# A change to a kernel

A Trainium2 kernel in raw Bass. Each change is traced through the code before it is run; then its result is given, and at the end why.

## The reference

~~~python
import numpy as np
import jax
import jax.numpy as jnp
def _softmax(x, axis=-1):
    return jax.nn.softmax(x, axis=axis)
def _gelu(x):
    return jax.nn.gelu(x, approximate=True)
def _silu(x):
    return jax.nn.silu(x)
def _sigmoid(x):
    return jax.nn.sigmoid(x)
def _layernorm(x, axis=-1, eps=1e-05):
    m = jnp.mean(x, axis=axis, keepdims=True)
    v = jnp.var(x, axis=axis, keepdims=True)
    return (x - m) / jnp.sqrt(v + eps)
def _scatter_add(tgt, idx, src, axis=0):
    return tgt.at[idx].add(src)
def _segment_sum(src, seg, n):
    return jax.ops.segment_sum(src, seg, n)
kernel_name = 'mk_recurrent_d1_jaxref_r4_cfdb0b'
def setup_inputs(seed: int=0):
    np.random.seed(seed)
    _w = jnp.asarray
    def _L0_attn_setup():
        import jax, jax.numpy as jnp
        import numpy as np
        B, T, D, H = (4, 512, 256, 16)
        HD = D // H
        def l2_norm(x, eps=1e-12):
            return x / jnp.maximum(jnp.linalg.norm(x, axis=-1, keepdims=True), eps)
        key = jax.random.key(seed)
        ks = jax.random.split(key, 11)
        std = 0.02
        w = lambda k, shape: jax.random.normal(k, shape, jnp.float32) * std
        return dict(x=jax.random.normal(ks[0], (B, T, D), jnp.float32), Wq=w(ks[1], (D, D)), Wk=w(ks[2], (D, D)), Wv=w(ks[3], (D, D)), Wgamma=w(ks[4], (D, H)), Wf1=w(ks[5], (D, HD)), Wf2=w(ks[6], (HD, D)), Wog1=w(ks[7], (D, HD)), Wog2=w(ks[8], (HD, D)), norm_w=jnp.ones((D,), jnp.float32), Wo=w(ks[9], (D, D)))
    _L0_attn_in = _L0_attn_setup()
    def _L0_ffn_setup():
        import jax, jax.numpy as jnp
        import numpy as np
        B, S, D = (2, 512, 256)
        E, K, DFF = (8, 2, 4 * 256)
        EPS_GATE = 1e-08
        EPS_LN = 1e-05
        key = jax.random.key(seed)
        ks = jax.random.split(key, 4)
        scaled = lambda k, shape, fan: jax.random.normal(k, shape, jnp.float32) / np.sqrt(fan).astype(np.float32)
        return {'x': jax.random.normal(ks[0], (B, S, D), jnp.float32), 'Wg': scaled(ks[1], (D, E), D), 'bg': jnp.zeros((E,), jnp.float32), 'W1': scaled(ks[2], (E, D, DFF), D), 'b1': jnp.zeros((E, DFF), jnp.float32), 'W2': scaled(ks[3], (E, DFF, D), DFF), 'b2': jnp.zeros((E, D), jnp.float32), 'gamma': jnp.ones((D,), jnp.float32), 'beta': jnp.zeros((D,), jnp.float32)}
    _L0_ffn_in = _L0_ffn_setup()
    _d = {'L0_attn_x': _L0_attn_in['x'], 'L0_attn_Wq': _L0_attn_in['Wq'], 'L0_attn_Wk': _L0_attn_in['Wk'], 'L0_attn_Wv': _L0_attn_in['Wv'], 'L0_attn_Wgamma': _L0_attn_in['Wgamma'], 'L0_attn_Wf1': _L0_attn_in['Wf1'], 'L0_attn_Wf2': _L0_attn_in['Wf2'], 'L0_attn_Wog1': _L0_attn_in['Wog1'], 'L0_attn_Wog2': _L0_attn_in['Wog2'], 'L0_attn_norm_w': _L0_attn_in['norm_w'], 'L0_attn_Wo': _L0_attn_in['Wo'], 'L0_ffn_Wg': _L0_ffn_in['Wg'], 'L0_ffn_bg': _L0_ffn_in['bg'], 'L0_ffn_W1': _L0_ffn_in['W1'], 'L0_ffn_b1': _L0_ffn_in['b1'], 'L0_ffn_W2': _L0_ffn_in['W2'], 'L0_ffn_b2': _L0_ffn_in['b2'], 'L0_ffn_gamma': _L0_ffn_in['gamma'], 'L0_ffn_beta': _L0_ffn_in['beta']}
    _x0 = _d['L0_attn_x']
    _d['L0_attn_x'] = jax.random.normal(jax.random.fold_in(jax.random.key(seed), 1), (8, 512, 256), dtype=_x0.dtype)
    del _x0
    return _d
def reference(L0_attn_x, L0_attn_Wq, L0_attn_Wk, L0_attn_Wv, L0_attn_Wgamma, L0_attn_Wf1, L0_attn_Wf2, L0_attn_Wog1, L0_attn_Wog2, L0_attn_norm_w, L0_attn_Wo, L0_ffn_Wg, L0_ffn_bg, L0_ffn_W1, L0_ffn_b1, L0_ffn_W2, L0_ffn_b2, L0_ffn_gamma, L0_ffn_beta):
    def _L0_attn_ref(x, Wq, Wk, Wv, Wgamma, Wf1, Wf2, Wog1, Wog2, norm_w, Wo):
        import jax, jax.numpy as jnp
        import numpy as np
        B, T, D, H = (4, 512, 256, 16)
        HD = D // H
        def l2_norm(x, eps=1e-12):
            return x / jnp.maximum(jnp.linalg.norm(x, axis=-1, keepdims=True), eps)
        b, n, d = x.shape
        q = jax.nn.silu(x @ Wq)
        k = jax.nn.silu(x @ Wk)
        v = x @ Wv
        log_f = jax.nn.log_sigmoid(x @ Wf1 @ Wf2)
        gamma = -jax.nn.sigmoid(x @ Wgamma)
        q = q.reshape(b, n, H, HD)
        k = l2_norm(k.reshape(b, n, H, HD))
        v = v.reshape(b, n, H, HD)
        gk = log_f.reshape(b, n, H, HD)
        a = k * gamma[..., None] * jnp.exp(gk)
        def step(S, inp):
            qt, kt, vt, at, gkt = inp
            S = S * jnp.exp(gkt)[..., None]
            sab = jnp.einsum('bhk,bhkv->bhv', at, S)
            S = S + kt[..., None] * (sab[..., None, :] + vt[..., None, :])
            ot = jnp.einsum('bhk,bhkv->bhv', qt, S)
            return (S, ot)
        seq = tuple((jnp.moveaxis(t, 1, 0) for t in (q, k, v, a, gk)))
        S0 = jnp.zeros((b, H, HD, HD), x.dtype)
        _, o = jax.lax.scan(step, S0, seq)
        o = jnp.moveaxis(o, 0, 1).reshape(b, n, d)
        o = o * jax.nn.sigmoid(x @ Wog1 @ Wog2)
        mu = o.mean(-1, keepdims=True)
        var = ((o - mu) ** 2).mean(-1, keepdims=True)
        o = (o - mu) * jax.lax.rsqrt(var + 1e-05) * norm_w
        return o @ Wo
    def _L0_ffn_ref(x, Wg, bg, W1, b1, W2, b2, gamma, beta):
        import jax, jax.numpy as jnp
        import numpy as np
        B, S, D = (2, 512, 256)
        E, K, DFF = (8, 2, 4 * 256)
        EPS_GATE = 1e-08
        EPS_LN = 1e-05
        b, s, d = x.shape
        xf = x.reshape(-1, d)
        T = xf.shape[0]
        num_experts = Wg.shape[1]
        logits = xf @ Wg + bg
        w = jax.nn.softmax(logits, axis=-1)
        top_w, top_idx = jax.lax.top_k(w, K)
        top_w = top_w / (top_w.sum(axis=-1, keepdims=True) + EPS_GATE)
        cw = jnp.zeros((T, num_experts), xf.dtype).at[jnp.arange(T)[:, None], top_idx].add(top_w)
        out = jnp.zeros_like(xf)
        for e in range(num_experts):
            h = jax.nn.gelu(xf @ W1[e] + b1[e], approximate=False)
            y = h @ W2[e] + b2[e]
            out = out + cw[:, e:e + 1] * y
        mu = out.mean(axis=-1, keepdims=True)
        var = out.var(axis=-1, keepdims=True)
        out = (out - mu) / jnp.sqrt(var + EPS_LN) * gamma + beta
        return out.reshape(b, s, d)
    x = L0_attn_x
    xn = _layernorm(x, axis=-1)
    s = _L0_attn_ref(xn, L0_attn_Wq, L0_attn_Wk, L0_attn_Wv, L0_attn_Wgamma, L0_attn_Wf1, L0_attn_Wf2, L0_attn_Wog1, L0_attn_Wog2, L0_attn_norm_w, L0_attn_Wo)
    g = _silu(_L0_ffn_ref(xn, L0_ffn_Wg, L0_ffn_bg, L0_ffn_W1, L0_ffn_b1, L0_ffn_W2, L0_ffn_b2, L0_ffn_gamma, L0_ffn_beta))
    x = x + s * g
    return x
_drawn_inputs = setup_inputs
def setup_inputs(seed=0):
    import zlib
    import numpy as np
    out = dict(_drawn_inputs(seed))
    spreads = {'L0_attn_norm_w': (1.0, 0.2),
     'L0_ffn_bg': (0.0, 0.1),
     'L0_ffn_b1': (0.0, 0.365),
     'L0_ffn_b2': (0.0, 0.1),
     'L0_ffn_gamma': (1.0, 0.2),
     'L0_ffn_beta': (0.0, 0.404)}
    factors = {'L0_attn_Wgamma': 8.0,
     'L0_attn_Wf1': 8.0,
     'L0_attn_Wf2': 8.0,
     'L0_attn_Wog1': 8.0,
     'L0_attn_Wog2': 8.0}
    for name, (base, spread) in spreads.items():
        noise = np.random.default_rng([zlib.crc32(name.encode()), seed]).standard_normal(out[name].shape)
        drawn = base * np.exp(spread * noise) if base else spread * noise
        out[name] = jnp.asarray(drawn.astype(out[name].dtype))
    for name, factor in factors.items():
        out[name] = (out[name] * factor).astype(out[name].dtype)
    return out
~~~

## The kernel

This version passes the check below. Parts that the changes do not touch are left out, as marked.

~~~python
from contextlib import ExitStack
import concourse.bass as bass
from concourse import mybir
F32 = mybir.dt.float32
ALU = mybir.AluOpType
ACT = mybir.ActivationFunctionType
AX = mybir.AxisListType
P = 128
B, T, D = 8, 512, 256
H, HD = 16, 16
E, DFF = 8, 1024
KC = D // P
FC = DFF // P
NT = B * T // P
NTB = T // P
REC = 5 * HD
A_, F_, K_, Q_, V_ = (HD * n for n in range(5))
MT = 256
MH = MT // P
NM = (2 * B * T - E) // MT + E
RING = 16
NP = RING // 2
NCH = T // RING
ROW = HD + 1
PREP = 8
CHAIN = 10
EPS = 1e-5
ZR = 3
ZP = NM * MT // NT // ZR
RS = 4
OB = 6
SL = 4
FR = 16
XW = D + 1
HEAD = 4
WOVEN = NCH - 4
LAG = 5
STATS = ((0, 4), (4, 8), (8, 16), (16, 24), (24, 32))
NORMS = tuple((q, q + 4) for q in range(0, NT - 4, 4)) + ((NT - 4, NT - 1), (NT - 1, NT))
GM = 8
def build(nc, x, wq, wk, wv, wgamma, wf1, wf2, wog1, wog2, norm_w, wo,
          wg, bg, w1, b1, w2, b2, gamma, beta, out):
    ctx = ExitStack()
    with ctx:
        def sb(name, shape):
            return ctx.enter_context(nc.sbuf_tensor(name, shape, F32))
        def ps(name, shape):
            return ctx.enter_context(nc.psum_tensor(name, shape, F32))
        def sem(name):
            return ctx.enter_context(nc.semaphore(name))
        rec_d = nc.dram_tensor("rec_d", [NCH, RING, B, H, REC], F32, kind="Internal").ap()
        xs_d = nc.dram_tensor("xs_d", [NM * MT, XW], F32, kind="Internal").ap()
        y_d = nc.dram_tensor("y_d", [NM * MT, D], F32, kind="Internal").ap()
        og_d = nc.dram_tensor("og_d", [NT, P, D], F32, kind="Internal").ap()
        o_d = nc.dram_tensor("o_d", [NCH, RING, B, D], F32, kind="Internal").ap()
        x_acc = sb("x_acc", [P, NT, XW])
        ident = sb("ident", [P, P])
        tri = sb("tri", [P, P])
        ones = sb("ones", [P, P])
        zero = sb("zero", [ZP, ZR * XW])
        w_kq = sb("w_kq", [P, KC, 2 * D])
        w_vgg = sb("w_vgg", [P, KC, D + H + E])
        w_low = sb("w_low", [P, KC, 2 * HD])
        w_up = sb("w_up", [2 * HD, 2 * D])
        wo_sb = sb("wo_sb", [P, KC, D])
        nw = sb("nw", [P, KC])
        wts = sb("wts", [P, 2 * 2 * KC * DFF])
        w1_sb = [wts[:, 2 * n * KC * DFF:(2 * n + 1) * KC * DFF].rearrange("p (c n) -> p c n", c=KC) for n in range(2)]
        w2_sb = [wts[:, (2 * n + 1) * KC * DFF:(2 * n + 2) * KC * DFF].rearrange("p (m n) -> p m n", m=FC)
                 for n in range(2)]
        b1_rows = sb("b1_rows", [E * FC, P])
        b1_sb = sb("b1_sb", [P, E * FC])
        b2_sb = sb("b2_sb", [1, E, D])
        bg_bc = sb("bg_bc", [P, E])
        gam_bc = sb("gam_bc", [P, D])
        bet_bc = sb("bet_bc", [P, D])
        stats = sb("stats", [P, NT, 6])
        nmean = sb("nmean", [P, NT])
        var = sb("var", [P, NT])
        rstd = sb("rstd", [P, NT])
        shift = sb("shift", [P, NT])
# ... lines 82 to 85 left out
        gs = sb("gs", [P, 6, NT])
        down8 = sb("down8", [P, E])
        xTs = [sb(f"xTs{n}", [P, KC, P]) for n in range(2)]
        t1 = [sb(f"t1_{n}", [2 * HD, P]) for n in range(2)]
# ... lines 90 to 93 left out
        f2 = work[:, o1 + 4 * D:o1 + 6 * D].rearrange("p (u n) -> p u n", u=2)
        ogs = work[:, o1 + 6 * D:o1 + 10 * D].rearrange("p (u n) -> p u n", u=RS)
        ksq = work[:, o1 + 10 * D:o1 + 11 * D]
        ss = sb("ss", [P, 2, H])
        ssm = sb("ssm", [P, 2, H])
        rinv = sb("rinv", [P, 2, H])
        gam = sb("gam", [P, 2, H])
        hT = work[:, 0:FC * MT].rearrange("p (m t) -> p m t", m=FC)
        o2 = FC * MT
        xg = [work[:, o2 + n * MH * XW:o2 + (n + 1) * MH * XW].rearrange("p (s d) -> p s d", s=MH) for n in range(2)]
        o3 = o2 + 2 * MH * XW
        ysb = [work[:, o3 + n * MH * D:o3 + (n + 1) * MH * D].rearrange("p (s d) -> p s d", s=MH) for n in range(2)]
        xgT = sb("xgT", [P, KC, MT])
        thr = sb("thr", [P, B * T // MT])
        tidx = sb("tidx", [P, NM])
        tot = sb("tot", [P, NT, E])
        cum = sb("cum", [P, NT, E])
        cmp16 = sb("cmp16", [P, E, B * T // MT])
        nte = sb("nte", [P, 3, E])
        cmpt = sb("cmpt", [P, NM, E - 1])
        etab_f = sb("etab_f", [P, NM])
        etab = ctx.enter_context(nc.sbuf_tensor("etab", [P, NM], mybir.dt.int32))
        slot = sb("slot", [P, NT, 2])
        idx = ctx.enter_context(nc.sbuf_tensor("idx", [P, 2 * NT], mybir.dt.uint32))
        ysum = sb("ysum", [P, NT])
        ynm = sb("ynm", [P, NT])
        ysq = sb("ysq", [P, NT])
        yrs = sb("yrs", [P, NT])
        ysh = sb("ysh", [P, NT])
        junk = sb("junk", [P, 2, D])
        szg = sb("szg", [P, SL, D])
        rbh = sb("rbh", [P, 2, RING, REC])
        state = sb("state", [P, 2, HD, HD])
        decayed = sb("decayed", [P, HD, HD])
        prod_a = sb("prod_a", [P, NP, 2, HD, ROW])
        prod_q = sb("prod_q", [P, 2, 2, HD, ROW])
        outer = sb("outer", [P, 2, HD, HD])
        ubuf = sb("ubuf", [P, 2, 2, HD])
        cross = sb("cross", [P, 2, NP, HD])
        pair = sb("pair", [P, 2, NP])
        obh = sb("obh", [P, OB, RING, HD])
        psA = [ps(f"psA{n}", [P, 512]) for n in range(2)]
        psB = [ps(f"psB{n}", [P, 512]) for n in range(2)]
# ... lines 137 to 166 left out
        s_f = sem("s_f")
        s_og = sem("s_og")
        s_f2 = sem("s_f2")
        s_kq = sem("s_kq")
        s_ksq = sem("s_ksq")
        s_ss = sem("s_ss")
        s_ssm = sem("s_ssm")
        s_fg = sem("s_fg")
        s_ng = sem("s_ng")
        s_kn = sem("s_kn")
        s_lg = sem("s_lg")
        s_rec = sem("s_rec")
        s_recd = [sem(f"s_recd{n}") for n in range(RS)]
        s_ogd = [sem(f"s_ogd{n}") for n in range(RS)]
        s_gt = sem("s_gt")
        s_exp = sem("s_exp")
        s_dG = sem("s_dG")
        s_sel = sem("s_sel")
        s_cnt = sem("s_cnt")
        s_slot = sem("s_slot")
        s_zero = sem("s_zero")
        s_gate1 = sem("s_gate1")
        s_idx = sem("s_idx")
        s_sc = sem("s_sc")
        s_b1t = sem("s_b1t")
        s_b1 = sem("s_b1")
        s_w1d = [sem(f"s_w1d{n}") for n in range(2)]
        s_w2d = [sem(f"s_w2d{n}") for n in range(2)]
        s_xg = [sem(f"s_xg{n}") for n in range(2)]
        s_xgT = sem("s_xgT")
        s_xgs = sem("s_xgs")
        s_yd = [sem(f"s_yd{n}") for n in range(2)]
        s_h = sem("s_h")
        s_hb = sem("s_hb")
        s_y = sem("s_y")
        s_ys = sem("s_ys")
        s_first = [sem(f"s_first{n}") for n in range(2)]
        s_both = [sem(f"s_both{n}") for n in range(2)]
        s_sum = sem("s_sum")
        s_ynm = sem("s_ynm")
        s_sq = sem("s_sq")
        s_yp = sem("s_yp")
        s_yr = sem("s_yr")
# ... lines 210 to 221 left out
        s_fl = [sem(f"s_fl{n}") for n in range(SL)]
        s_mul = sem("s_mul")
        s_fb = sem("s_fb")
        s_fs = sem("s_fs")
        s_fv = sem("s_fv")
        s_fp = sem("s_fp")
        s_fr = sem("s_fr")
        s_on = sem("s_on")
        s_oT = sem("s_oT")
        s_oTs = sem("s_oTs")
        s_s = sem("s_s")
        s_sgm = sem("s_sgm")
        s_xl = [sem(f"s_xl{n}") for n in range(SL)]
        s_res = sem("s_res")
        s_out = [sem(f"s_out{n}") for n in range(SL)]
        x_v = x.rearrange("b (n t) d -> n b t d", t=RING)
        out_v = out.rearrange("b (n t) d -> n b t d", t=RING)
        rec_w = rec_d.rearrange("n t b h c -> n b t (h c)")
        rec_r = rec_d.rearrange("n t b h c -> n (b h) t c")
        o_w = o_d.rearrange("n t b (h v) -> n (b h) t v", v=HD)
        o_r = o_d.rearrange("n t b d -> n b t d")
        xs_z = xs_d.rearrange("(n p r) d -> n p (r d)", p=ZP, r=ZR)
        xs_v = xs_d.rearrange("(t s p) d -> t p s d", s=MH, p=P)
        y_v = y_d.rearrange("(t s p) d -> t p s d", s=MH, p=P)
        w1_v = w1.rearrange("e (c p) n -> e p c n", p=P)
        w2_v = w2.rearrange("e (m p) n -> e p m n", p=P)
        N_W, N_C = 10, 7
        block = ctx.enter_context(nc.Block())
        def per_tile(eng, step, s=2):
            for n in range(s):
                step(n, n, True, False)
            with eng.Fori(1, NT // s - 1) as turn:
                for u in range(s):
                    step(turn * s + u, u, False, False)
            for n in range(NT - s, NT):
                step(n, n % s, False, True)
        @block.sync
        def _(sp):
            def load_x(g):
                for n in range(*STATS[g]):
                    sp.dma_start(x_acc[:, n, 0:D], x_v[n]).then_inc(s_x[g], 16)
            load_x(0)
            for n, w in enumerate((wf1, wog1)):
# ... lines 265 to 283 left out
            def spill(n):
                u4 = n % RS
                sp.wait_ge(s_og, n + 1)
                sp.dma_start(og_d[n], ogs[:, u4, :]).then_inc(s_ogd[u4], 16)
                sp.wait_ge(s_rec, n + 1)
                sp.wait_ge(s_f, n + 1)
                sp.wait_ge(s_v, n + 1)
                sp.dma_start(rec_w[n], rec[:, u4, :, :].rearrange("p h c -> p (h c)")).then_inc(s_recd[u4], 16)
            def load_chunk(c, u):
                sp.dma_start(rbh[:, u, :, :], rec_r[c]).then_inc(s_rb[u], 16)
            def store_chunk(c):
                sp.dma_start(o_w[c], obh[:, c % OB, :, :]).then_inc(s_od[c % OB], 16)
            def next_chunk(c):
                sp.wait_ge(s_o, (c + 1) * NP)
                sp.wait_ge(s_recd[(c + 2) % RS], 16 * ((c + 2) // RS + 1))
                load_chunk(c + 2, c % 2)
            for n in range(NT):
                spill(n)
                if n < 2:
                    sp.wait_ge(s_recd[n % RS], 16)
                    load_chunk(n, n)
                sp.dma_start(xs_z[n], zero[:, :]).then_inc(s_zero, 16)
                done, at = divmod(n - HEAD + 1, NP)
                if at == 0 and done > 0:
                    next_chunk(done - 1)
            for c in range(3):
                store_chunk(c)
            for c in range(3, WOVEN - 1):
                next_chunk(c)
                store_chunk(c)
            for u in range(2):
                sp.wait_ge(s_yd[u], 16 * ((NM + 1 - u) // 2))
            for u in range(RS):
                sp.wait_ge(s_ogd[u], 16 * (NT // RS))
            def fetch(n):
                sp.wait_ge(s_od[n % OB], 16 * (n // OB + 1))
                if n >= FR:
                    sp.wait_ge(s_oT, n - FR + 1)
                if n >= SL:
                    sp.wait_ge(s_mul, n - SL + 1)
                sp.dma_start(f_on[:, n % FR, :], o_r[n]).then_inc(s_fl[n % SL], 16)
                sp.dma_start(fog[:, n % SL, :], og_d[n]).then_inc(s_fl[n % SL], 16)
            def fetch_x(n):
                if n >= SL:
                    sp.wait_ge(s_out[n % SL], 16 * (n // SL))
                sp.dma_start(fx[:, n % SL, :], x_v[n]).then_inc(s_xl[n % SL], 16)
            def store(n):
                sp.wait_ge(s_res, n + 1)
                sp.dma_start(out_v[n], fx[:, n % SL, :]).then_inc(s_out[n % SL], 16)
# ... lines 333 to 357 left out
        def _(pool):
            pool.memset(w_up[:, :], 0.0).then_inc(s_pool0, 1)
            pool.memset(zero[:, :], 0.0).then_inc(s_pool0, 1)
            pool.memset(ident[:, :], 0.0).then_inc(s_id, 1)
            pool.memset(tri[:, :], 1.0).then_inc(s_id, 1)
            pool.memset(ones[:, :], 1.0).then_inc(s_id, 1)
            pool.memset(neghalf[:, :], -0.5).then_inc(s_id, 1)
            for row, first, step in ((down8, E, -1), (thr, 0, MT), (tidx, 0, 1)):
                pool.iota(row[:, :], [[step, row.shape[1]]], base=first, channel_multiplier=0,
                          allow_small_or_imprecise_dtypes=True).then_inc(s_id, 1)
            pool.wait_ge(s_id, 7)
# ... lines 369 to 372 left out
            def scales(g):
                lo, hi = STATS[g]
                pool.wait_ge(s_var, g + 1)
                pool.tensor_tensor(rstd[:, lo:hi], var[:, lo:hi], neghalf[:, lo:hi], ALU.pow).then_inc(s_pr, 1)
                pool.wait_ge(s_pr, g + 1)
                pool.tensor_tensor(shift[:, lo:hi], nmean[:, lo:hi], rstd[:, lo:hi], ALU.mult).then_inc(s_rstd, hi - lo)
            def factors(n, u, first, last):
                pool.wait_ge(s_f2, n + 1)
                pool.wait_ge(s_gam, n + 1)
                pool.tensor_tensor(f2[:, u, :].rearrange("p (h c) -> p h c", h=H), f2[:, u, :].rearrange("p (h c) -> p h c", h=H),
                                   gam[:, u, :].unsqueeze(2).broadcast_to([P, H, HD]), ALU.mult).then_inc(s_fg, 1)
                pool.wait_ge(s_ss, n + 1)
                pool.tensor_scalar(ssm[:, u, :], ss[:, u, :], 1e-24, None, ALU.max).then_inc(s_ssm, 1)
                pool.wait_ge(s_ssm, n + 1)
                if not first:
                    pool.wait_ge(s_kn, n - 1)
                pool.tensor_tensor(rinv[:, u, :], ssm[:, u, :], neghalf[:, 0:H], ALU.pow).then_inc(s_ng, 1)
            scales(0)
            scales(1)
            for n in range(3):
                factors(n, n % 2, n < 2, False)
                scales(n + 2)
            for n in range(3, NT):
                factors(n, n % 2, False, False)
            pool.wait_ge(s_zero, 16 * NT)
            pool.wait_ge(s_slot, 2)
            pool.wait_ge(s_xn, NT)
            pool.wait_ge(s_gate1, 1)
            pool.tensor_copy(idx[:, :], slot[:, :, :].rearrange("p t c -> p (t c)")).then_inc(s_idx, 1)
            pool.wait_ge(s_idx, 1)
            def scatter(n, c):
                pool.indirect_dma_start(xs_d, bass.IndirectOffsetOnAxis(idx[:, 2 * n + c:2 * n + c + 1], 0),
                                        x_acc[:, n, :], None).then_inc(s_sc, 16)
            for n in range(NT):
                scatter(n, 0)
            pool.wait_ge(s_sc, 16 * NT)
            pool.tensor_copy(x_acc[:, :, D], gs[:, 4, :]).then_inc(s_idx, 1)
            pool.wait_ge(s_idx, 2)
            for n in range(NT):
                scatter(n, 1)
            pool.wait_ge(s_sc, 32 * NT)
            for u in range(2):
                pool.wait_ge(s_yd[u], 16 * ((NM + 1 - u) // 2))
            def gather_first(g):
                for n in range(g * GM, (g + 1) * GM):
                    pool.indirect_dma_start(x_acc[:, n, 0:D], None, y_d,
                                            bass.IndirectOffsetOnAxis(idx[:, 2 * n:2 * n + 1], 0)).then_inc(s_first[g % 2], 16)
            def gather_second(g):
                pool.wait_ge(s_first[g % 2], 16 * GM * (g // 2 + 1))
                for n in range(g * GM, (g + 1) * GM):
                    pool.indirect_dma_start(x_acc[:, n, 0:D], None, y_d,
                                            bass.IndirectOffsetOnAxis(idx[:, 2 * n + 1:2 * n + 2], 0),
                                            compute_op=ALU.add).then_inc(s_both[g % 2], 16)
            def spreads(g):
                lo, hi = g * GM, (g + 1) * GM
                pool.wait_ge(s_sq, hi)
                pool.tensor_scalar(ysq[:, lo:hi], ysq[:, lo:hi], 1.0 / D, EPS, ALU.mult, ALU.add).then_inc(s_yp, 1)
                pool.wait_ge(s_yp, 2 * g + 1)
                pool.tensor_tensor(yrs[:, lo:hi], ysq[:, lo:hi], neghalf[:, lo:hi], ALU.pow).then_inc(s_yp, 1)
                pool.wait_ge(s_yp, 2 * g + 2)
                pool.wait_ge(s_ynm, g + 1)
                pool.tensor_tensor(ysh[:, lo:hi], ynm[:, lo:hi], yrs[:, lo:hi], ALU.mult).then_inc(s_yr, 1)
            def affine(n):
                pool.wait_ge(s_yn, n + 1)
                pool.tensor_tensor(x_acc[:, n, 0:D], x_acc[:, n, 0:D], gam_bc[:, :], ALU.mult).then_inc(s_zm, 1)
                pool.wait_ge(s_zm, n + 1)
                pool.tensor_tensor(x_acc[:, n, 0:D], x_acc[:, n, 0:D], bet_bc[:, :], ALU.add).then_inc(s_z, 1)
            def gate(n):
                pool.wait_ge(s_sz, n + 1)
                pool.tensor_tensor(x_acc[:, n, 0:D], x_acc[:, n, 0:D], szg[:, n % SL, :], ALU.mult).then_inc(s_g2, 1)
# ... lines 443 to 460 left out
            def out_scales(q):
                lo, hi = NORMS[q]
                pool.wait_ge(s_fv, q + 1)
                pool.tensor_tensor(rstd[:, lo:hi], var[:, lo:hi], neghalf[:, lo:hi], ALU.pow).then_inc(s_fp, 1)
                pool.wait_ge(s_fp, q + 1)
                pool.tensor_tensor(shift[:, lo:hi], nmean[:, lo:hi], rstd[:, lo:hi], ALU.mult).then_inc(s_fr, hi - lo)
            def sum_up(n):
                pool.wait_ge(s_xl[n % SL], 16 * (n // SL + 1))
                pool.wait_ge(s_sgm, n + 1)
                pool.tensor_tensor(fx[:, n % SL, :], fx[:, n % SL, :], f_sg[:, n % SL, :], ALU.add).then_inc(s_res, 1)
            for s in range((NCH - WOVEN) * NP):
                for q, (lo, hi) in enumerate(NORMS):
# ... lines 473 to 481 left out
        def _(act):
            def normal(n):
                act.wait_ge(s_rstd, n + 1)
                act.activation(x_acc[:, n, 0:D], x_acc[:, n, 0:D], ACT.Identity, bias=shift[:, bass.ds(n, 1)],
                               scale=rstd[:, bass.ds(n, 1)]).then_inc(s_xn, 1)
            def turned(n, u, first):
                act.wait_ge(s_T, n + 1)
                if not first:
                    act.wait_ge(s_L, n - 1)
                    act.wait_ge(s_Bp, n - 1)
                act.activation(xTs[u][:, :, :], psT[u][:, 0:D].rearrange("p (c t) -> p c t", c=KC), ACT.Copy)\
                    .then_inc(s_xTs, 1)
            def heads(row):
                return row.rearrange("p (h c) -> p h c", h=H)
            def silus(n, u4, first, last):
                u = u4 % 2
                first, last, no_record = first and u4 < 2, last and u4 >= RS - 2, first
                if not last:
                    normal(n + 2)
                act.wait_ge(s_L, n + 1)
                if not first:
                    act.wait_ge(s_Fp, n - 1)
                act.activation(t1[u][:, :], psT[u][0:2 * HD, D:D + P], ACT.Copy).then_inc(s_t1, 1)
                if not (last and u == 1):
                    turned(n + 1, (u + 1) % 2, first and u == 0)
                act.wait_ge(s_A, n + 1)
# ... lines 508 to 545 left out
            def expert_of(t):
                return act.value_load(etab[0:1, bass.ds(t, 1)], min_val=0, max_val=E - 1)
            def load_w1(e, v):
                act.dma_start(w1_sb[v][:, :, :], w1_v[e]).then_inc(s_w1d[v], 16)
            def load_w2(e, v):
                act.dma_start(w2_sb[v][:, :, :], w2_v[e]).then_inc(s_w2d[v], 16)
            def load_rows(t, v):
                act.dma_start(xg[v][:, :, :], xs_v[t]).then_inc(s_xg[v], 16)
            def turn_rows(t, v):
                act.wait_ge(s_xgT, t + 1)
                act.activation(xgT[:, :, :], psT[v][:, :].rearrange("p (c t) -> p c t", c=KC), ACT.Copy).then_inc(s_xgs, 1)
            def expert_tile(t, v, first, last):
                e = act.value_load(etab[0:1, bass.ds(t, 1)], min_val=0, max_val=E - 1)
                for m in range(FC):
                    act.wait_ge(s_h, t * FC + (m + 1))
                    act.activation(hT[:, m, :], ph[m % 4][:, 0:MT], ACT.Gelu,
                                   bias=b1_sb[:, bass.ds(e * FC + m, 1)]).then_inc(s_hb, 1)
                if last == 0:
                    later = expert_of(t + 2)
# ... lines 565 to 567 left out
                for q in range(MH):
                    act.wait_ge(s_y, t * MH + (q + 1))
                    if not first:
                        act.wait_ge(s_yd[v], (t // 2) * 16)
                    act.activation(ysb[v][:, q, :], psF[q][:, 0:D], ACT.Copy, scale=xg[v][:, q, D:D + 1]).then_inc(s_ys, 1)
                if last == 0:
                    load_w2(later, v)
                act.wait_ge(s_ys, t * MH + (MH + 2))
                if last == 0:
                    load_rows(t + 2, v)
# ... lines 578 to 633 left out
        def _(pe):
            def turn(n, u, first):
                pe.wait_ge(s_xn, n + 1)
                if not first:
                    pe.wait_ge(s_t1, n - 1)
                for c in range(KC):
                    mm = pe.transpose(psT[u][:, c * P:(c + 1) * P], x_acc[:, n, c * P:(c + 1) * P], ident[:, :])
                mm.then_inc(s_T, 1)
            def project(n, u, first, last):
                if not (last and u == 1):
                    turn(n + 1, (u + 1) % 2, first and u == 0)
# ... lines 645 to 679 left out
            def turn_rows(t, v, nth):
                pe.wait_ge(s_xg[v], nth * 16 + 16)
                for c in range(KC):
                    for q in range(MH):
                        mm = pe.transpose(psT[v][:, c * MT + q * P:c * MT + (q + 1) * P],
                                          xg[v][:, q, c * P:(c + 1) * P], ident[:, :])
                mm.then_inc(s_xgT, 1)
            def expert_tile(t, v, nth, last):
                pe.wait_ge(s_w1d[v], nth * 16 + 16)
                pe.wait_ge(s_w2d[v], nth * 16 + 16)
# ... lines 690 to 699 left out
                for q in range(MH):
                    pe.wait_ge(s_ys, t * MH + (q + 1))
                    for m in range(FC):
                        if q == 0:
# ... lines 704 to 728 left out
        def _(dve):
            def spread(lo, hi, count, at):
                st = stats[:, lo:hi, :]
                n = hi - lo
                me, mo, ve, vo = st[:, :, 1], st[:, :, 4], st[:, :, 2], st[:, :, 5]
                dve.tensor_tensor(lt[:, 1, 0:n], me, mo, ALU.subtract).then_inc(count, 1)
                dve.tensor_tensor(lt[:, 0, 0:n], me, mo, ALU.add).then_inc(count, 1)
                dve.tensor_tensor(lt[:, 2, 0:n], ve, vo, ALU.add).then_inc(count, 1)
                dve.wait_ge(count, at + 1)
                dve.scalar_tensor_tensor(out=lt[:, 1, 0:n], in0=lt[:, 1, 0:n], scalar=D / 4.0, in1=lt[:, 1, 0:n],
                                         op0=ALU.mult, op1=ALU.mult).then_inc(count, 1)
                dve.wait_ge(count, at + 2)
                dve.tensor_scalar(nmean[:, lo:hi], lt[:, 0, 0:n], -0.5, None, ALU.mult).then_inc(count, 1)
                dve.wait_ge(count, at + 4)
                dve.tensor_tensor(lt[:, 2, 0:n], lt[:, 2, 0:n], lt[:, 1, 0:n], ALU.add).then_inc(count, 1)
                dve.wait_ge(count, at + 6)
            def in_stats(g):
                lo, hi = STATS[g]
                dve.wait_ge(s_x[g], 16 * (hi - lo))
                for n in range(lo, hi):
                    dve.bn_stats(stats[:, n, :], x_acc[:, n, 0:D]).then_inc(s_st, 1)
                dve.wait_ge(s_st, hi)
                spread(lo, hi, s_stc, 6 * g)
                dve.tensor_scalar(var[:, lo:hi], lt[:, 2, 0:hi - lo], 1.0 / D, EPS, ALU.mult, ALU.add).then_inc(s_var, 1)
            def heads(row):
                return row.rearrange("p (h c) -> p h c", h=H)
            def sides(row):
                return row.rearrange("p (s h c) -> p h s c", s=2, h=H)
            def silu(n):
                u, u4 = n % 2, n % RS
                dve.wait_ge(s_sg, n + 1)
                if n >= RS:
                    dve.wait_ge(s_recd[u4], (n // RS) * 16)
                dve.tensor_tensor(rec[:, u4, :, K_:K_ + 2 * HD].rearrange("p h (s c) -> p h s c", s=2), sides(psA[u][:, :]),
                                  sides(sg[:, u, :]), ALU.mult).then_inc(s_kq, 1)
            def square_sums(n):
                u = n % 2
                dve.wait_ge(s_v, n + 1)
                dve.tensor_tensor(logits[:, n, :], psB[u][:, D + H:D + H + E], bg_bc[:, :], ALU.add).then_inc(s_lg, 1)
                dve.wait_ge(s_ksq, n + 1)
                if n >= 2:
                    dve.wait_ge(s_ssm, n - 1)
                dve.tensor_reduce(ss[:, u, :], heads(ksq), AX.X, ALU.add).then_inc(s_ss, 1)
            def scale_k(n):
                u, u4 = n % 2, n % RS
                dve.wait_ge(s_ng, n + 1)
                dve.tensor_tensor(rec[:, u4, :, K_:K_ + HD], rec[:, u4, :, K_:K_ + HD],
                                  rinv[:, u, :].unsqueeze(2).broadcast_to([P, H, HD]), ALU.mult).then_inc(s_kn, 1)
            def scale_a(n):
                u, u4 = n % 2, n % RS
                dve.wait_ge(s_kn, n + 1)
                dve.wait_ge(s_fg, n + 1)
                dve.scalar_tensor_tensor(out=rec[:, u4, :, A_:A_ + HD], in0=rec[:, u4, :, K_:K_ + HD], scalar=-1.0,
                                         in1=heads(f2[:, u, :]), op0=ALU.mult, op1=ALU.mult).then_inc(s_rec, 1)
            def route():
                wide = [P, NT, E]
                def over_e(v):
                    return gs[:, v, :].unsqueeze(2).broadcast_to(wide)
                rank = down8[:, :].unsqueeze(1).broadcast_to(wide)
                done = [0]
                def link(ins):
                    ins.then_inc(s_dG, 1)
                    done[0] += 1
                    dve.wait_ge(s_dG, done[0])
                ex, pr, m1, rest_, m2 = (gw[:, i, :, :] for i in range(5))
                dve.wait_ge(s_lg, NT)
                dve.wait_ge(s_id, 9)
                link(dve.tensor_reduce(gs[:, 0, :], logits[:, :, :], AX.X, ALU.max))
                dve.tensor_tensor(ex, logits[:, :, :], over_e(0), ALU.subtract).then_inc(s_gt, 1)
                dve.wait_ge(s_exp, 1)
                link(dve.tensor_reduce(gs[:, 1, :], ex, AX.X, ALU.add))
                link(dve.reciprocal(gs[:, 1, :], gs[:, 1, :]))
                link(dve.tensor_tensor(pr, ex, over_e(1), ALU.mult))
                def largest(values, top, at, mask):
                    link(dve.tensor_reduce(gs[:, top, :], values, AX.X, ALU.max))
                    link(dve.tensor_tensor(mask, values, over_e(top), ALU.is_equal))
                    link(dve.tensor_tensor(mask, mask, rank, ALU.mult))
                    link(dve.tensor_reduce(gs[:, at, :], mask, AX.X, ALU.max))
                    link(dve.tensor_tensor(mask, rank, over_e(at), ALU.is_equal))
                largest(pr, 2, 3, m1)
                link(dve.scalar_tensor_tensor(out=rest_.rearrange("p t e -> p (t e)"), in0=m1.rearrange("p t e -> p (t e)"),
                                              scalar=-2.0, in1=pr.rearrange("p t e -> p (t e)"), op0=ALU.mult, op1=ALU.add))
                largest(rest_, 4, 5, m2)
                dve.tensor_tensor(sel.rearrange("p (t e) -> p t e", e=E), m1, m2, ALU.add).then_inc(s_sel, 1)
                link(dve.tensor_tensor(gs[:, 0, :], gs[:, 2, :], gs[:, 4, :], ALU.add))
                link(dve.tensor_scalar(gs[:, 0, :], gs[:, 0, :], 1e-8, None, ALU.add))
                link(dve.reciprocal(gs[:, 0, :], gs[:, 0, :]))
                link(dve.tensor_tensor(gs[:, 4, :], gs[:, 4, :], gs[:, 0, :], ALU.mult))
                dve.wait_ge(s_xn, NT)
                dve.tensor_tensor(x_acc[:, :, D], gs[:, 2, :], gs[:, 0, :], ALU.mult).then_inc(s_gate1, 1)
                dve.wait_ge(s_cnt, 2)
                link(dve.tensor_copy(tot[:, :, :], psT[1][:, 0:NT * E].rearrange("p (t e) -> p t e", e=E)))
                for e in range(E):
                    link(dve.tensor_tensor_scan(cum[:, :, e], ones[:, 0:NT], tot[:, :, e], 0.0, ALU.mult, ALU.add))
                link(dve.tensor_tensor(cmp16[:, :, :], cum[:, NT - 1, :].unsqueeze(2).broadcast_to([P, E, B * T // MT]),
                                       thr[:, :].unsqueeze(1).broadcast_to([P, E, B * T // MT]), ALU.is_gt))
                link(dve.tensor_reduce(nte[:, 0, :], cmp16[:, :, :], AX.X, ALU.add))
                link(dve.tensor_tensor_scan(nte[:, 1, :], ones[:, 0:E], nte[:, 0, :], 0.0, ALU.mult, ALU.add))
                link(dve.tensor_tensor(nte[:, 2, :], nte[:, 1, :], nte[:, 0, :], ALU.subtract))
                link(dve.tensor_scalar(nte[:, 2, :], nte[:, 2, :], float(MT), None, ALU.mult))
                link(dve.tensor_tensor(cum[:, :, :], cum[:, :, :], tot[:, :, :], ALU.subtract))
                link(dve.tensor_tensor(cum[:, :, :], cum[:, :, :], psT[0][:, 0:NT * E].rearrange("p (t e) -> p t e", e=E), ALU.add))
                link(dve.tensor_tensor(cum[:, :, :], cum[:, :, :], nte[:, 2, :].unsqueeze(1).broadcast_to(wide), ALU.add))
                for c, mask in enumerate((m1, m2)):
                    link(dve.tensor_tensor(mask, mask, cum[:, :, :], ALU.mult))
                    link(dve.tensor_reduce(slot[:, :, c], mask, AX.X, ALU.add))
                across = [P, NM, E - 1]
                link(dve.tensor_tensor(cmpt[:, :, :], tidx[:, :].unsqueeze(2).broadcast_to(across),
                                       nte[:, 1, 0:E - 1].unsqueeze(1).broadcast_to(across), ALU.is_ge))
                link(dve.tensor_reduce(etab_f[:, :], cmpt[:, :, :], AX.X, ALU.add))
                dve.tensor_copy(etab[:, :], etab_f[:, :]).then_inc(s_slot, 2)
            def gate_o(n):
                dve.wait_ge(s_fl[n % SL], 32 * (n // SL + 1))
                dve.tensor_tensor(f_on[:, n % FR, :], f_on[:, n % FR, :], fog[:, n % SL, :], ALU.mult).then_inc(s_mul, 1)
            def out_stats(n):
                dve.wait_ge(s_mul, n + 1)
                dve.bn_stats(stats[:, n, :], f_on[:, n % FR, :]).then_inc(s_fb, 1)
            def out_spread(q):
                lo, hi = NORMS[q]
                dve.wait_ge(s_fb, hi)
                spread(lo, hi, s_fs, 6 * q)
                dve.tensor_scalar(var[:, lo:hi], lt[:, 2, 0:hi - lo], 1.0 / D, EPS, ALU.mult, ALU.add).then_inc(s_fv, 1)
            def gated(n):
                dve.wait_ge(s_s, n + 1)
                dve.wait_ge(s_g2, n + 1)
                if n >= SL:
                    dve.wait_ge(s_res, n - SL + 1)
                dve.tensor_tensor(f_sg[:, n % SL, :], psA[n % 2][:, 0:D], x_acc[:, n, 0:D], ALU.mult).then_inc(s_sgm, 1)
            def prepare(c, u):
# ... lines 858 to 867 left out
                dve.tensor_tensor(k1, k1, f2_, ALU.mult).then_inc(s_prep, 1)
                dve.tensor_reduce(pair[:, :, :], cross[:, :, :, :], AX.X, ALU.add).then_inc(s_prep, 1)
                dve.wait_ge(s_prep, c * PREP + 6)
                dve.tensor_tensor(f2_, f1, f2_, ALU.mult).then_inc(s_prep, 1)
                dve.wait_ge(s_prep, c * PREP + PREP)
            def over_k(row):
                return row.unsqueeze(2).broadcast_to([P, HD, HD])
            def over_v(row):
                return row.unsqueeze(1).broadcast_to([P, HD, HD])
            def read_second(g, n, par, u):
                dve.tensor_tensor(prod_q[:, 1 - par, 1, :, 0:HD], state[:, par, :, :], over_v(rbh[:, u, 2 * n + 1, Q_:Q_ + HD]),
                                  ALU.mult).then_inc(s_q2, 1)
            def output(g, n, par, v):
                dve.wait_ge(s_q2, g)
                dve.tensor_reduce(obh[:, v, 2 * n:2 * n + 2, :], prod_q[:, 1 - par, :, :, :], AX.X, ALU.add).then_inc(s_o, 1)
            def two_steps(g, n, u, before, stored, tile=None, out_tile=None):
                par = n % 2
                old, new = state[:, par, :, :], state[:, 1 - par, :, :]
                u1, u2 = ubuf[:, par, 0, :], ubuf[:, par, 1, :]
                done = g * CHAIN + 1
                if tile is not None and tile < NT:
                    silu(tile)
                if out_tile is not None and out_tile < NT - 1:
                    gate_o(out_tile)
                dve.wait_ge(s_chain, done)
# ... lines 893 to 896 left out
                dve.wait_ge(s_chain, done + 1)
                dve.tensor_reduce(ubuf[:, par, :, :], prod_a[:, n, :, :, :], AX.X, ALU.add).then_inc(s_chain, 1)
                if before:
                    read_second(g, before[0], par, before[1])
                dve.wait_ge(s_chain, done + 3)
                dve.scalar_tensor_tensor(out=u2, in0=u1, scalar=pair[:, 0, n:n + 1], in1=u2, op0=ALU.mult, op1=ALU.add)\
                    .then_inc(s_chain, 1)
                dve.tensor_tensor(outer[:, 0, :, :], over_v(rbh[:, u, 2 * n, K_:K_ + HD]), over_k(u1), ALU.mult).then_inc(s_chain, 1)
                dve.tensor_scalar(prod_q[:, par, 0, :, HD], u1, pair[:, 1, n:n + 1], None, ALU.mult).then_inc(s_chain, 1)
                dve.wait_ge(s_chain, done + 4)
                dve.tensor_tensor(outer[:, 1, :, :], over_v(rbh[:, u, 2 * n + 1, K_:K_ + HD]), over_k(u2), ALU.mult)\
                    .then_inc(s_chain, 1)
                if tile is not None:
                    scale_k(tile - 1)
                    if tile < NT:
                        square_sums(tile)
                dve.wait_ge(s_chain, done + 5)
                dve.tensor_tensor(decayed[:, :, :], decayed[:, :, :], outer[:, 0, :, :], ALU.add).then_inc(s_chain, 1)
                dve.tensor_tensor(prod_q[:, par, 0, :, 0:HD], old, over_v(rbh[:, u, 2 * n, Q_:Q_ + HD]), ALU.mult).then_inc(s_chain, 1)
                if tile is not None:
                    scale_a(tile - 1)
                if out_tile is not None and out_tile < NT - 1:
                    out_stats(out_tile)
                dve.wait_ge(s_chain, done + 8)
                dve.tensor_tensor(new, decayed[:, :, :], outer[:, 1, :, :], ALU.add).then_inc(s_chain, 1)
                if out_tile is not None and out_tile >= LAG:
                    gated(out_tile - LAG)
                if before:
# ... lines 925 to 927 left out
                for q, (lo, hi) in enumerate(NORMS):
                    if out_tile is not None and out_tile == hi - 1 and hi < NT:
                        out_spread(q)
            def chunk(c, u, slots=None, outs=None):
                dve.wait_ge(s_rb[u], c // 2 * 16 + 16)
                prepare(c, u)
                for n in range(NP):
                    before = (n - 1, u) if n else (NP - 1, 1 - u)
                    if slots is not None and slots + n == NT + 1:
                        route()
                    two_steps(c * NP + n, n, u, before if c or n else None,
                              (s_od[c % OB], c // OB * 16) if n == 1 and c >= OB else None,
                              slots + n if slots is not None and slots + n <= NT else None,
                              outs + n if outs is not None else None)
# ... lines 942 to 967 left out
_INS = ['L0_attn_x', 'L0_attn_Wq', 'L0_attn_Wk', 'L0_attn_Wv', 'L0_attn_Wgamma', 'L0_attn_Wf1', 'L0_attn_Wf2',
        'L0_attn_Wog1', 'L0_attn_Wog2', 'L0_attn_norm_w', 'L0_attn_Wo', 'L0_ffn_Wg', 'L0_ffn_bg', 'L0_ffn_W1',
        'L0_ffn_b1', 'L0_ffn_W2', 'L0_ffn_b2', 'L0_ffn_gamma', 'L0_ffn_beta']
_OUTS = [((B, T, D), 'float32')]
def kernel(**inputs):
# ... lines 973 to 978 left out
    for name in _INS:
        a = _np.ascontiguousarray(inputs[name])
        arrays[f"in_{name}_dram"] = a
        args.append(nc.dram_tensor(f"in_{name}_dram", a.shape, _mybir.dt.from_np(a.dtype), kind="ExternalInput").ap())
    for i, (shape, dtype) in enumerate(_OUTS):
        dt = _mybir.dt.from_np(_np.dtype(dtype))
        args.append(nc.dram_tensor(f"out_{i}_dram", shape, dt, kind="ExternalOutput").ap())
# ... lines 986 to 990 left out
~~~

## The check

Each version is built for the chip and then run in the instruction-level simulator with its race detector on. The run must end, and the outputs must be finite and agree with the reference within bounds. A version can fail by a data race, a semaphore race, a deadlock, NaN or inf, wrong values, a read of memory that it has not written, or a refusal by the build. The simulator fills memory that was never written with NaN and refuses most reads of bytes that still belong to an earlier tile.

## Change 1, to the kernel above

~~~diff
--- before.py
+++ after.py
@@ -49,7 +49,7 @@
         def sem(name):
             return ctx.enter_context(nc.semaphore(name))
         rec_d = nc.dram_tensor("rec_d", [NCH, RING, B, H, REC], F32, kind="Internal").ap()
-        xs_d = nc.dram_tensor("xs_d", [NM * MT, XW], F32, kind="Internal").ap()
+        xs_d = nc.dram_tensor("xs_d", [(NM + 1) * MT, XW], F32, kind="Internal").ap()
         y_d = nc.dram_tensor("y_d", [NM * MT, D], F32, kind="Internal").ap()
         og_d = nc.dram_tensor("og_d", [NT, P, D], F32, kind="Internal").ap()
         o_d = nc.dram_tensor("o_d", [NCH, RING, B, D], F32, kind="Internal").ap()
@@ -57,7 +57,7 @@
         ident = sb("ident", [P, P])
         tri = sb("tri", [P, P])
         ones = sb("ones", [P, P])
-        zero = sb("zero", [ZP, ZR * XW])
+        zero = sb("zero", [P, MH * XW])
         w_kq = sb("w_kq", [P, KC, 2 * D])
         w_vgg = sb("w_vgg", [P, KC, D + H + E])
         w_low = sb("w_low", [P, KC, 2 * HD])
@@ -112,6 +112,8 @@
         nte = sb("nte", [P, 3, E])
         cmpt = sb("cmpt", [P, NM, E - 1])
         etab_f = sb("etab_f", [P, NM])
+        pad_f = sb("pad_f", [P, E])
+        ptab = ctx.enter_context(nc.sbuf_tensor("ptab", [P, E], mybir.dt.int32))
         etab = ctx.enter_context(nc.sbuf_tensor("etab", [P, NM], mybir.dt.int32))
         slot = sb("slot", [P, NT, 2])
         idx = ctx.enter_context(nc.sbuf_tensor("idx", [P, 2 * NT], mybir.dt.uint32))
@@ -185,6 +187,7 @@
         s_cnt = sem("s_cnt")
         s_slot = sem("s_slot")
         s_zero = sem("s_zero")
+        s_ptab = sem("s_ptab")
         s_gate1 = sem("s_gate1")
         s_idx = sem("s_idx")
         s_sc = sem("s_sc")
@@ -240,7 +243,6 @@
         rec_r = rec_d.rearrange("n t b h c -> n (b h) t c")
         o_w = o_d.rearrange("n t b (h v) -> n (b h) t v", v=HD)
         o_r = o_d.rearrange("n t b d -> n b t d")
-        xs_z = xs_d.rearrange("(n p r) d -> n p (r d)", p=ZP, r=ZR)
         xs_v = xs_d.rearrange("(t s p) d -> t p s d", s=MH, p=P)
         y_v = y_d.rearrange("(t s p) d -> t p s d", s=MH, p=P)
         w1_v = w1.rearrange("e (c p) n -> e p c n", p=P)
@@ -302,10 +304,13 @@
                 if n < 2:
                     sp.wait_ge(s_recd[n % RS], 16)
                     load_chunk(n, n)
-                sp.dma_start(xs_z[n], zero[:, :]).then_inc(s_zero, 16)
                 done, at = divmod(n - HEAD + 1, NP)
                 if at == 0 and done > 0:
                     next_chunk(done - 1)
+            sp.wait_ge(s_ptab, 1)
+            for e in range(E):
+                row = sp.value_load(ptab[0:1, e:e + 1], min_val=0, max_val=NM * MT)
+                sp.dma_start(xs_d[bass.ds(row, MT), :].rearrange("(p r) d -> p (r d)", p=P), zero[:, :]).then_inc(s_zero, 16)
             for c in range(3):
                 store_chunk(c)
             for c in range(3, WOVEN - 1):
@@ -394,7 +399,7 @@
                 scales(n + 2)
             for n in range(3, NT):
                 factors(n, n % 2, False, False)
-            pool.wait_ge(s_zero, 16 * NT)
+            pool.wait_ge(s_zero, 16 * E)
             pool.wait_ge(s_slot, 2)
             pool.wait_ge(s_xn, NT)
             pool.wait_ge(s_gate1, 1)
@@ -826,6 +831,8 @@
                 link(dve.tensor_tensor_scan(nte[:, 1, :], ones[:, 0:E], nte[:, 0, :], 0.0, ALU.mult, ALU.add))
                 link(dve.tensor_tensor(nte[:, 2, :], nte[:, 1, :], nte[:, 0, :], ALU.subtract))
                 link(dve.tensor_scalar(nte[:, 2, :], nte[:, 2, :], float(MT), None, ALU.mult))
+                link(dve.tensor_tensor(pad_f[:, :], nte[:, 2, :], cum[:, NT - 1, :], ALU.add))
+                dve.tensor_copy(ptab[:, :], pad_f[:, :]).then_inc(s_ptab, 1)
                 link(dve.tensor_tensor(cum[:, :, :], cum[:, :, :], tot[:, :, :], ALU.subtract))
                 link(dve.tensor_tensor(cum[:, :, :], cum[:, :, :], psT[0][:, 0:NT * E].rearrange("p (t e) -> p t e", e=E), ALU.add))
                 link(dve.tensor_tensor(cum[:, :, :], cum[:, :, :], nte[:, 2, :].unsqueeze(1).broadcast_to(wide), ALU.add))
~~~

### Trace

1. The hunks, in order.
 - `xs_d` grows from `NM * MT` rows to `(NM + 1) * MT`.
 - `zero` changes from `[ZP, ZR * XW]` to `[P, MH * XW]`.
 - New SBUF tensors `pad_f` `[P, E]` fp32 and `ptab` `[P, E]` int32; new semaphore `s_ptab`.
 - The view `xs_z` is removed.
 - SP: the 32 zeroing DMAs in the `spill` loop go. After that loop come `sp.wait_ge(s_ptab, 1)` and eight zeroing DMAs at register offsets.
 - Pool: the wait on `s_zero` goes from `16 * NT` to `16 * E`.
 - DVE `route`: `pad_f` is computed, then `ptab` is copied and increments `s_ptab`.

2. Numbers. `NM = (2*4096 - 8)//256 + 8 = 31 + 8 = 39`. `NM * MT` is 9984 rows, and `xs_d` is now 10240 rows of 257 floats. The old `ZP = 39*256/32/3 = 104` and `ZR = 3`, so 32 old DMAs of 312 rows covered exactly 9984 rows. `zero` is now 514 floats, 2056 bytes per partition, against 3084 before. The two small tables add 64 bytes, so SBUF use falls.

3. Does the new view match? `xs_d[ds(row, 256), :]` is [256, 257]. With `p=P` it gives r = 2 and shape [128, 514], equal to `zero`. The load bound is `max_val=NM * MT` = 9984, and 9984 + 256 = 10240 is the exact tensor end. `xs_v` now has 40 tiles, and t = 0..38 address the same rows as before. No out-of-bounds access here.

4. Is `ptab` right, and ordered? `nte[:, 2, :]` holds start tile times 256 through a `link`. `cum[:, NT - 1, :]` holds each expert's inclusive total, because `tot` has not yet been subtracted. `pad_f` is therefore the first row after expert e's last used row. The `link` on `pad_f` waits before the copy reads it, and before `cum` is overwritten by the subtraction. Values are whole numbers under 2^24, so the int32 copy is exact. The copy increments `s_ptab`, SP waits for 1, and nothing rewrites `ptab` in the printed lines. All partitions are written, so row 0 is valid.

5. Can SP's new wait starve DVE? In the loop, `divmod(n - 3, 8)` gives next_chunk(0) at n = 11, next_chunk(1) at 19 and next_chunk(2) at 27. These load chunks 2, 3 and 4. `route()` runs when `slots + n == NT + 1` = 33. The `chunk` call's `slots` argument is left out, but the SP schedule with `HEAD` = 4 pairs tile 4 with step 0. Tile 33 is then step 29: chunk 3, n = 5. Chunk 3 is already loaded. The last `spill(31)` needs `s_rec` 32, from `scale_a(31)` at tile 32, one step earlier. `route` waits on `s_lg`, `s_exp`, `s_cnt`, `s_xn` and `s_id`, none of which depends on a later SP command in the printed lines. SP then proceeds to the stores and to `next_chunk(3)`, which loads chunk 5. No cycle appears.

6. Does the Pool count still cover all zeroing? Eight DMAs at 16 give 128 = `16 * E`. The full total means that every zero DMA has landed, as the Trainium skill's DMA page says about waiting for the full increment. The scatters follow that wait, so a zero block that spills into the next expert's rows is later overwritten where that expert has data.

7. Can two zero blocks overlap while in flight? Block e starts at start_e + count_e and is 256 long. It can reach at most 256 rows into expert e+1. Block e+1 starts at start_{e+1} + count_{e+1}. Overlap needs a count below 256, while the mean is 8192/8 = 1024. The drawn router weights are moderate, so overlap is improbable. Race possible only for a very small expert.

8. Who waited for `zero`'s memset? It increments `s_pool0`. SP's initial waits are partly in left-out lines, and the removed DMA carried no wait of its own. The new one comes later on the same engine.

9. Which rows does anyone read, and are they all written now? ACT's `load_rows(t, v)` reads `xs_v[t]`, all 256 rows. Both SP and Pool wait for `s_yd[u]` at `16 * ((NM + 1 - u) // 2)`: 20 stores for u = 0 and 19 for u = 1, in total 39. So all tiles t = 0..38 are processed whatever the routing; `load_rows(t + 2, v)` has no condition on the routing.

10. How many tiles carry data? Used tiles U = sum of ceil(count_e/256). The counts sum to 8192 = 32 tiles, so U is 32 to 39, and 256*(U - 32) is the total of the eight pads. Pads of about 128 each give near 1024, hence U near 36.

11. Trial with U = 36. Expert 7 ends at 36*256 - pad_7 = 9216 - pad_7. Its zero block ends at 9472 - pad_7, which is at most 9472, the end of tile 36. With pad_7 = 128, rows 9088..9343 are zeroed. Rows 9344..9983 (half of tile 36, all of tiles 37 and 38) receive no zero. No other expert's block reaches there, because their pads lie before expert 7's start unless expert 7 is nearly empty. The scatters write only slots below 9216.

12. When would this be harmless? The block must reach 9984. That needs U = 39, or U = 38 with pad_7 = 0. U = 39 needs pads totalling 1792, an average of 224 out of at most 255. U = 38 needs 1536 in total with none from expert 7. Both are very unlikely for these inputs.

13. Does a guard skip the tail? `etab_f` counts the experts whose cumulative tile bound is at or below the tile index over e = 0..6, so tail tiles get expert 7, a valid index. They are computed like the others. The old 9984-row zero fill gave them defined bytes; the new blocks cover only padding directly after each expert. The added 40th tile handles only block overflow.

14. Consequence. `act.dma_start(xg[v][:, :, :], xs_v[t])` copies never-written DRAM for the tail. `turn_rows` transposes it, the Gelu stage and the `scale=xg[v][:, q, D:D + 1]` evacuation use it, and `ysb` goes to `y_d`. The gathers fetch only real slots, so the final output might be finite. The unwritten rows are NaN in the simulator, though, and the read itself is a read of unwritten memory.

15. Weighing. Deadlock, bounds, table arithmetic and semaphore totals close. Overlapping zero DMAs are only possible with a tiny expert. The unwritten tail tiles are read on every schedule for nearly any routing. The forecast is a failure by reading never-written rows of `xs_d` in the last expert tiles. NaN reported in transit is the neighbouring way to name it.

Verdict before the run: it reads memory that it has not written, or goes out of bounds (chance of passing: 7 in 100).

### Result

The version produced NaN or inf.

~~~text
NonfiniteError: xs_d has 31611 nan elements, 48.046875%
~~~

## Trying a fix

Steps 9 and 11 found this: 31611 elements at 48.046875% make a read of 65792 = 256 * 257, one `xs_v` tile, with 123 of its 256 rows NaN. That is step 11's half-zeroed tile with pad_7 = 123. The repair must define every tail row; fixed zero DMAs over tiles 32 to 38 do so.

~~~diff
--- before.py
+++ after.py
@@ -28,4 +28,5 @@
 ZR = 3
 ZP = NM * MT // NT // ZR
+TAIL = NM - 2 * B * T // MT
 RS = 4
 OB = 6
@@ -244,4 +245,5 @@
         o_w = o_d.rearrange("n t b (h v) -> n (b h) t v", v=HD)
         o_r = o_d.rearrange("n t b d -> n b t d")
+        xs_z = xs_d.rearrange("(n p r) d -> n p (r d)", p=P, r=MH)
         xs_v = xs_d.rearrange("(t s p) d -> t p s d", s=MH, p=P)
         y_v = y_d.rearrange("(t s p) d -> t p s d", s=MH, p=P)
@@ -305,4 +307,6 @@
                     sp.wait_ge(s_recd[n % RS], 16)
                     load_chunk(n, n)
+                if n < TAIL:
+                    sp.dma_start(xs_z[NM - TAIL + n], zero[:, :]).then_inc(s_zero, 16)
                 done, at = divmod(n - HEAD + 1, NP)
                 if at == 0 and done > 0:
@@ -310,4 +314,5 @@
             sp.wait_ge(s_ptab, 1)
             for e in range(E):
+                sp.wait_ge(s_zero, 16 * (TAIL + e))
                 row = sp.value_load(ptab[0:1, e:e + 1], min_val=0, max_val=NM * MT)
                 sp.dma_start(xs_d[bass.ds(row, MT), :].rearrange("(p r) d -> p (r d)", p=P), zero[:, :]).then_inc(s_zero, 16)
@@ -400,5 +405,5 @@
             for n in range(3, NT):
                 factors(n, n % 2, False, False)
-            pool.wait_ge(s_zero, 16 * E)
+            pool.wait_ge(s_zero, 16 * (TAIL + E))
             pool.wait_ge(s_slot, 2)
             pool.wait_ge(s_xn, NT)
~~~

Rows 8192 to 9983 are zeroed by 7 fixed DMAs; below 8192 each row is data or padding inside a 256-row block. The wait before each block orders overlapping zero writes, the tail and a small expert included. The Pool total is 16 * 15 = 240. No SBUF is added. The risk is a race that the NaN hid, or the memset of `zero`, likely ordered before SP's first zeroing DMA as it was before the change. Chance of passing: 88 in 100.

The patched version passed the check.

The run confirms that the unwritten tail was the fault, and it found no race in the patched version. Because the patch also orders the blocks, the run does not show whether the unordered blocks of change 1 would have passed the race detector. The patched version was not run on a chip. The patch cures the fault. It gives up the overlap between the eight blocks: the waits after the first block's matter only where an expert has fewer than 256 rows, and no run tested them alone. Seven fixed fills return. The order of `zero`'s memset remains a guess at left-out lines.

## Why change 1 failed

The deciding rule, that never-written memory is NaN, comes from the stated check. Before the change, 32 DMAs of 312 rows zeroed all 9984 rows, so every tile that ACT loads was defined whatever the routing.

On a chip those tiles would hold stale bytes. They contain no real slot, and the gathers read only slots in `idx`, so by the code the output is unharmed; not run.

The trace in hindsight. Steps 9 to 12 decided the case, with all 39 tiles read and the last block ending at most at the end of tile U. The result confirms step 11's shape, with a slightly smaller pad than the trial's. The run stopped on NaN in `xs_d`, which step 15 named only as the neighbouring description. Step 5 rested on the unseen `slots` argument and step 8 on left-out waits; the patched version's pass agrees with both conclusions for this schedule but does not show the lines. Step 7's overlap of zero blocks is ordered in the patched version by the wait before each block, which also separates them from the seven tail fills.

To carry over. When a full zero fill is narrowed to padding computed at run time, compare the filled and scattered rows with every row that a fixed-count loop still loads, including the tiles after the last group.
